# A change to a kernel

A Trainium2 kernel in Tile. Each change is traced through the code before it is run; then its result is given, and at the end why.

## The inputs

The reference program's inputs, by name, type and shape:

~~~text
x: float32 [2, 256, 64, 64]
L0_conv_w_qkv: float32 [768, 256]
L0_conv_w_proj: float32 [256, 256]
L1_conv_g_w: float32 [256, 256]
L1_conv_g_b: float32 [256]
L1_conv_theta_w: float32 [64, 64]
L1_conv_theta_b: float32 [64]
L1_conv_phi_w: float32 [64, 192]
L1_conv_phi_b: float32 [64]
L1_conv_W_w: float32 [256, 256]
L1_conv_W_b: float32 [256]
L1_conv_bn_gamma: float32 [256]
L1_conv_bn_beta: float32 [256]
L1_conv_bn_mean: float32 [256]
L1_conv_bn_var: float32 [256]
~~~

## The kernel

This version passes the check below.

~~~python
import math
from contextlib import ExitStack
import concourse.bass as bass
import concourse.tile as tile
from concourse import mybir
from concourse._compat import with_exitstack
from concourse.masks import make_identity
F32 = mybir.dt.float32
BF16 = mybir.dt.bfloat16
AF = mybir.ActivationFunctionType
ALU = mybir.AluOpType
AX = mybir.AxisListType
B, C, HH, WW = 2, 256, 64, 64
N = HH * WW
HEADS, D = 8, 32
QH = 4
QUADS = HEADS // QH
CM = C // 4
M = N // 4
P = 128
NC = C // P
NB = 512
NI = N // NB
NJ = N // P
EPS = 1e-5
G_B, W_B, GAMMA, BETA, MEAN, VAR, THETA_B, PHI_B = 0, 2, 4, 6, 8, 10, 12, 13
NPAR = 14
@with_exitstack
def conv_attention(
    ctx: ExitStack,
    tc: tile.TileContext,
    x: bass.AP,
    wqk: bass.AP,
    wv: bass.AP,
    wproj: bass.AP,
    gw: bass.AP,
    ww: bass.AP,
    thetaw: bass.AP,
    phiw: bass.AP,
    params: bass.AP,
    out: bass.AP,
):
    nc = tc.nc
    scale = 1.0 / math.sqrt(D)
    const = ctx.enter_context(tc.tile_pool(name="const", bufs=1))
    big = ctx.enter_context(tc.tile_pool(name="big", bufs=1))
    xs = ctx.enter_context(tc.tile_pool(name="xs", bufs=2))
    qkv = ctx.enter_context(tc.tile_pool(name="qkv", bufs=2))
    work = ctx.enter_context(tc.tile_pool(name="work", bufs=2))
    probs = ctx.enter_context(tc.tile_pool(name="probs", bufs=8))
    ps_s = ctx.enter_context(tc.tile_pool(name="ps_s", bufs=2, space=bass.MemoryType.PSUM))
    ps_m = ctx.enter_context(tc.tile_pool(name="ps_m", bufs=4, space=bass.MemoryType.PSUM))
    def scores(name):
        return ps_s.tile([P, 2, NB], F32, tag="s", name=name)
    def scratch(name):
        return ps_m.tile([P, NB], F32, tag="m", name=name)
    wqk_sb = const.tile([P, NC, QUADS, 2, P], F32, name="wqk_sb")
    wv_sb = const.tile([P, NC, C], F32, name="wv_sb")
    wproj_sb = const.tile([P, NC, C], F32, name="wproj_sb")
    gw_sb = const.tile([P, NC, C], F32, name="gw_sb")
    ww_sb = const.tile([P, NC, C], F32, name="ww_sb")
    theta_w = const.tile([CM, 2 * CM], F32, name="theta_w")
    phi_w = const.tile([P, NC, 2 * CM], F32, name="phi_w")
    par = const.tile([P, NPAR], F32, name="par")
    def load_x(b, i, name):
        t = xs.tile([P, NC, NB], F32, tag="x", name=f"x_{name}_{b}_{i}")
        nc.sync.dma_start(
            out=t, in_=x[b].rearrange("(o p) n -> p o n", p=P)[:, :, bass.ts(i, NB)]
        )
        return t
    nc.scalar.dma_start(out=wqk_sb, in_=wqk.rearrange("(o p) a t m -> p o a t m", p=P))
    nc.scalar.dma_start(out=wv_sb, in_=wv.rearrange("(o p) m -> p o m", p=P))
    nc.scalar.dma_start(out=wproj_sb, in_=wproj.rearrange("(o p) m -> p o m", p=P))
    nc.scalar.dma_start(out=gw_sb, in_=gw.rearrange("(o p) m -> p o m", p=P))
    nc.scalar.dma_start(out=ww_sb, in_=ww.rearrange("(o p) m -> p o m", p=P))
    nc.scalar.dma_start(out=theta_w, in_=thetaw)
    nc.scalar.dma_start(out=par, in_=params)
    nc.gpsimd.memset(phi_w[0:CM, 0, :], 0.0)
    nc.scalar.dma_start(out=phi_w[CM:P, 0, :], in_=phiw[0 : P - CM, :])
    nc.scalar.dma_start(out=phi_w[:, 1, :], in_=phiw[P - CM :, :])
    ident = const.tile([P, P], F32, name="ident")
    make_identity(nc, ident)
    ident_b = const.tile([P, P], BF16, name="ident_b")
    nc.vector.tensor_copy(ident_b, ident)
    ones = const.tile([P, P], F32, name="ones")
    nc.gpsimd.memset(ones, 1.0)
    ones_b = const.tile([P, P], BF16, name="ones_b")
    nc.vector.tensor_copy(ones_b, ones)
    bn_scale = const.tile([P, NC], F32, name="bn_scale")
    bn_shift = const.tile([P, NC], F32, name="bn_shift")
    nc.vector.tensor_scalar_add(bn_scale, par[:, VAR : VAR + NC], EPS)
    nc.scalar.activation(bn_scale, bn_scale, AF.Sqrt)
    nc.vector.reciprocal(bn_scale, bn_scale)
    nc.vector.tensor_mul(bn_scale, bn_scale, par[:, GAMMA : GAMMA + NC])
    nc.vector.tensor_sub(bn_shift, par[:, W_B : W_B + NC], par[:, MEAN : MEAN + NC])
    nc.vector.tensor_mul(bn_shift, bn_shift, bn_scale)
    nc.vector.tensor_add(bn_shift, bn_shift, par[:, BETA : BETA + NC])
    terms = [const.tile([P, NB // P, QH, D], BF16, name=f"terms_{i}") for i in range(2)]
    for t in terms:
        nc.gpsimd.memset(t, 0.0)
    def negate(name, n, neg):
        t = terms[n % 2]
        rest = work.tile([P, NB // P, QH], F32, tag="rest", name=f"rest_{name}")
        nc.gpsimd.tensor_copy(t[:, :, :, 0], neg)
        nc.gpsimd.tensor_sub(rest, neg, t[:, :, :, 0])
        nc.gpsimd.tensor_copy(t[:, :, :, 1], rest)
        nc.gpsimd.tensor_sub(rest, rest, t[:, :, :, 1])
        nc.gpsimd.tensor_copy(t[:, :, :, 2], rest)
        def rows():
            pt = scratch(f"pt_{name}")
            for j in range(NB // P):
                nc.tensor.matmul(
                    pt[:, bass.ts(j, P)],
                    t[:, j].rearrange("p h d -> p (h d)"),
                    ident_b,
                    start=True,
                    stop=True,
                )
            to = work.tile([P, NB], BF16, tag="rows", name=f"rows_{name}")
            nc.scalar.copy(to, pt)
            return to
        return rows
    def prepare(b, qd, done):
        n = f"{b}_{qd}"
        bank = scratch if b or qd >= QUADS else lambda name: scores(name)[:, 0, :]
        q = qkv.tile([P, N], F32, tag="q", name=f"q_{n}")
        k = qkv.tile([P, N], F32, tag="k", name=f"k_{n}")
        v = qkv.tile([P, NJ, QH, D], F32, tag="v", name=f"v_{n}")
        done[:] = [q, k, v]
        for i in range(NI):
            cols = bass.ts(i, NB)
            xc = load_x(b, i, f"qkv{qd}")
            for t, to in enumerate((q, k)):
                pq = bank(f"pq_{n}_{i}_{t}")
                for c in range(NC):
                    nc.tensor.matmul(
                        pq, wqk_sb[:, c, qd, t, :], xc[:, c, :], start=(c == 0), stop=(c == NC - 1)
                    )
                nc.scalar.copy(to[:, cols], pq)
                yield
            pv = bank(f"pv_{n}_{i}")
            for j in range(NB // P):
                for c in range(NC):
                    nc.tensor.matmul(
                        pv[:, bass.ts(j, P)],
                        xc[:, c, bass.ts(j, P)],
                        wv_sb[:, c, bass.ts(qd, P)],
                        start=(c == 0),
                        stop=(c == NC - 1),
                    )
            nc.scalar.copy(v[:, bass.ts(i, NB // P)].rearrange("p j h d -> p (j h d)"), pv)
            yield
    reduced = None
    def maxima(b, qd, i, q, k, n, done):
        nonlocal reduced
        part = work.tile([P, NB // P, QH, NI], F32, tag="part", name=f"part_{b}_{qd}_{i}")
        for j in range(NI):
            for g in range(NB // P):
                for pair in (1, 0):
                    for h in (2 * pair, 2 * pair + 1):
                        ps = scratch(f"ps_{b}_{qd}_{i}_{g}_{j}_{h}")
                        nc.tensor.matmul(
                            ps,
                            q[bass.ts(h, D), bass.ds(i * NB + g * P, P)],
                            k[bass.ts(h, D), bass.ts(j, NB)],
                            start=True,
                            stop=True,
                        )
                        reduced = nc.vector.tensor_reduce(
                            part[:, g, h, j : j + 1], ps, AX.X, ALU.max
                        )
                    yield
        neg = work.tile([P, NB // P, QH], F32, tag="neg", name=f"neg_{b}_{qd}_{i}")
        nc.vector.tensor_reduce(neg, part, AX.X, ALU.max, negate=True)
        done.append(negate(f"{b}_{qd}_{i}", n, neg))
    QUAD = [(b, qd) for b in range(B) for qd in range(QUADS)]
    made = {w: [] for w in QUAD}
    steps = {w: prepare(*w, made[w]) for w in QUAD}
    rows = []
    def all_maxima():
        for w in QUAD:
            if w != QUAD[0]:
                for _ in steps[w]:
                    pass
            for i in range(NI):
                yield from maxima(*w, i, *made[w][:2], len(rows), rows)
    maxes = all_maxima()
    def advance(steps, n=1):
        for _ in range(n):
            next(steps, None)
    seen = set()
    def make_rows():
        for i, r in enumerate(rows):
            if callable(r):
                if i in seen:
                    rows[i] = r()
                seen.add(i)
    def attend(b, y):
        class Block:
            def __init__(self, qd, i):
                self.n, self.qd, self.i = f"{b}_{qd}_{i}", qd, i
                self.q, self.k, self.v = made[b, qd]
                self.rows = QUAD.index((b, qd)) * NI + i
                self.num = None
                self.sums = {}
        def score(s, pair, blk, j):
            for t in range(2):
                h = 2 * pair + t
                nc.tensor.matmul(
                    s[:, t, :],
                    blk.k[bass.ts(h, D), bass.ts(j, P)],
                    blk.q[bass.ts(h, D), bass.ts(blk.i, NB)],
                    start=False,
                    stop=True,
                )
        def subtract(s, pair, blk):
            for t in range(2):
                h = 2 * pair + t
                nc.tensor.matmul(
                    s[:, t, :],
                    ones_b[bass.ts(h, D), :],
                    rows[blk.rows][bass.ts(h, D), :],
                    start=True,
                    stop=False,
                )
        def exponentials(s, pair, blk, j):
            p = probs.tile([P, 2, NB], F32, tag="p", name=f"p_{blk.n}_{j}_{pair}")
            nc.scalar.activation(p, s, AF.Exp, scale=scale)
            return p
        def weigh(two):
            blk, j, _ = two[0]
            w = scratch(f"w_{blk.n}_{j}")
            for n, (_, j, p) in enumerate(two):
                for h in range(QH):
                    nc.tensor.matmul(
                        w[bass.ts(h, D), :],
                        blk.v[:, j, h, :],
                        p[h // 2][:, h % 2, :],
                        start=(n == 0),
                        stop=(n == 1),
                    )
            if blk.num is None:
                blk.num = work.tile([P, NB], F32, tag="num", name=f"num_{blk.n}")
                nc.scalar.copy(blk.num, w)
            else:
                nc.vector.tensor_add(blk.num, blk.num, w)
        def add(blk, j, p):
            if j == 0:
                blk.sums[0] = p[0]
            else:
                total = blk.sums[0]
                if j == 1:
                    blk.sums[0] = work.tile(
                        [P, 2, NB], F32, tag="sum0", name=f"sum0_{blk.n}", bufs=1
                    )
                nc.gpsimd.tensor_add(blk.sums[0], total, p[0])
            n = 1 + j % 2
            if j < 2:
                blk.sums[n] = work.tile(
                    [P, 2, NB], F32, tag=f"sum{n}", name=f"sum{n}_{blk.n}", bufs=1
                )
                nc.sync.dma_start(out=blk.sums[n], in_=p[1])
            else:
                nc.gpsimd.dma_start(out=blk.sums[n], in_=p[1], accum_op=ALU.add)
        def normalize(blk, two):
            den = scratch(f"den_{blk.n}")
            last = [p for _, _, p in two]
            for n in range(4):
                for h in range(QH):
                    pair = h // 2
                    mine = [p[pair] for p in last]
                    mine += [blk.sums[0]] if pair == 0 else [blk.sums[1], blk.sums[2]]
                    if n < len(mine):
                        nc.tensor.matmul(
                            den[bass.ts(h, D), :],
                            ones[:, :D],
                            mine[n][:, h % 2, :],
                            start=(n == 0),
                            stop=(n == len(mine) - 1),
                        )
            r = work.tile([P, NB], F32, tag="r", name=f"r_{blk.n}", bufs=1)
            nc.scalar.copy(r, den)
            yield
            for c in range(8):
                cols = bass.ts(c, NB // 8)
                with tc.issue_after(reduced.ins):
                    nc.vector.reciprocal(r[:, cols], r[:, cols])
                yield
            nc.gpsimd.tensor_mul(y[:, blk.qd, bass.ts(blk.i, NB)], blk.num, r)
        waiting = []
        normal = iter(())
        def between(behind):
            nonlocal normal
            if waiting:
                two, waiting[:] = waiting[:2], waiting[2:]
                weigh(two)
                if two[1][1] == NJ - 1:
                    normal = normalize(two[0][0], two)
            advance(normal)
            make_rows()
            advance(behind)
        for qd in range(QUADS):
            later = QUAD[QUAD.index((b, qd)) + 1 :]
            behind = steps[later[0]] if later else iter(())
            for i in range(NI):
                blk = Block(qd, i)
                for j in range(NJ):
                    p = []
                    for pair in range(2):
                        s = scores(f"s_{blk.n}_{j}_{pair}")
                        subtract(s, pair, blk)
                        advance(maxes)
                        score(s, pair, blk, j)
                        p.append(exponentials(s, pair, blk, j))
                    if j < NJ - 2:
                        add(blk, j, p)
                    if j % 2 == 0:
                        between(behind if j % 4 == 0 else iter(()))
                    else:
                        advance(normal)
                    waiting.append((blk, j, p))
        between(iter(()))
        for _ in normal:
            pass
    def project(b, y):
        for i in range(NI):
            cols = bass.ts(i, NB)
            xc = load_x(b, i, "res")
            s = scores(f"proj_{b}_{i}")
            for o in range(NC):
                for c in range(NC):
                    nc.tensor.matmul(
                        s[:, o, :],
                        wproj_sb[:, c, bass.ts(o, P)],
                        y[:, c, cols],
                        start=(c == 0),
                        stop=(c == NC - 1),
                    )
            nc.vector.tensor_add(y[:, :, cols], s, xc)
    def pooled(ap):
        return ap.rearrange("p (r a w b) -> p r w a b", a=2, w=WW // 2, b=2)
    def non_local(b, y):
        theta = qkv.tile([P, N], F32, tag="q", name=f"theta_{b}")
        kv = qkv.tile([P, M + NC * M], F32, tag="k", name=f"kv_{b}")
        phi = kv[:, :M]
        wg = kv[:, M:].rearrange("p (m o) -> p m o", o=C)
        g = qkv.tile([P, NC, M], F32, tag="v", name=f"g_{b}")
        for i in range(NI):
            cols, small = bass.ts(i, NB), bass.ts(i, NB // 4)
            s = scores(f"tp_{b}_{i}")
            nc.tensor.matmul(s[:, 0, :], theta_w, y[:CM, 0, cols], start=True, stop=True)
            for c in range(NC):
                nc.tensor.matmul(
                    s[:, 1, :], phi_w[:, c, :], y[:, c, cols], start=(c == 0), stop=(c == NC - 1)
                )
            nc.scalar.activation(
                theta[:, cols], s[:, 0, :], AF.Identity, bias=par[:, THETA_B : THETA_B + 1]
            )
            nc.vector.tensor_reduce(
                phi[:, small].rearrange("p (r w) -> p r w", w=WW // 2),
                pooled(s[:, 1, :]),
                AX.XY,
                ALU.max,
            )
            nc.vector.tensor_scalar_add(
                phi[:, small], phi[:, small], par[:, PHI_B : PHI_B + 1]
            )
            s = scores(f"g_{b}_{i}")
            for o in range(NC):
                for c in range(NC):
                    nc.tensor.matmul(
                        s[:, o, :],
                        gw_sb[:, c, bass.ts(o, P)],
                        y[:, c, cols],
                        start=(c == 0),
                        stop=(c == NC - 1),
                    )
                nc.vector.tensor_reduce(
                    g[:, o, small].rearrange("p (r w) -> p r w", w=WW // 2),
                    pooled(s[:, o, :]),
                    AX.XY,
                    ALU.max,
                )
                nc.vector.tensor_scalar_add(
                    g[:, o, small], g[:, o, small], par[:, G_B + o : G_B + o + 1]
                )
        for t in range(M // P // 2):
            a = scratch(f"wg_{b}_{t}")
            for j in range(2):
                for c in range(NC):
                    nc.tensor.matmul(
                        a[:, bass.ts(j, C)],
                        g[:, c, bass.ts(2 * t + j, P)],
                        ww_sb[:, c, :],
                        start=(c == 0),
                        stop=(c == NC - 1),
                    )
            nc.scalar.copy(
                wg[:, bass.ts(t, 2), :].rearrange("p m o -> p (m o)"), a
            )
        ready = []
        def maxima1():
            for i in range(NI):
                neg = work.tile([P, NB // P, QH], F32, tag="neg1", name=f"neg1_{b}_{i}")
                nc.gpsimd.memset(neg, 0.0)
                for g in range(NB // P):
                    f = scores(f"f_{b}_{i}_{g}")
                    for h in range(2):
                        half = bass.ts(h, CM)
                        nc.tensor.matmul(
                            f[:, h, :],
                            theta[half, bass.ds(i * NB + g * P, P)],
                            phi[half, bass.ts(h, NB)],
                            start=True,
                            stop=True,
                        )
                    nc.vector.tensor_reduce(neg[:, g, 0:1], f, AX.XY, ALU.max, negate=True)
                    if g < NB // P - 1:
                        yield
                nc.vector.tensor_copy(neg[:, :, 2], neg[:, :, 0])
                ready.append(negate(f"l1_{b}_{i}", i, neg))
                yield
        maxes1 = maxima1()
        dst = out[b].rearrange("(o p) n -> p o n", p=P)
        last = M // P // 2 - 1
        acc, waiting = {}, None
        def weigh(i, t, p):
            if t == 0:
                acc[i] = [scratch(f"y_{b}_{i}_0"), scratch(f"y_{b}_{i}_1")]
                acc[i].append(p)
            else:
                total = probs.tile([P, 2, NB], F32, tag="p", name=f"sum_{b}_{i}_{t}")
                nc.gpsimd.tensor_add(total, acc[i][NC], p)
                acc[i][NC] = total
            for j in range(2):
                edge = dict(start=(t == 0 and j == 0), stop=(t == last and j == 1))
                for o in range(NC):
                    nc.tensor.matmul(
                        acc[i][o], wg[:, 2 * t + j, bass.ts(o, P)], p[:, j, :], **edge
                    )
            if t == last:
                finish.append(i)
        finish = []
        def result(i):
            cols = bass.ts(i, NB)
            den = scratch(f"den1_{b}_{i}")
            for j in range(2):
                nc.tensor.matmul(
                    den, ones, acc[i][NC][:, j, :], start=(j == 0), stop=(j == 1)
                )
            r = work.tile([P, NB], F32, tag="r", name=f"r1_{b}_{i}", bufs=1)
            z = probs.tile([P, NC, NB], F32, tag="p", name=f"z_{b}_{i}")
            nc.vector.reciprocal(r, den)
            for o in range(NC):
                nc.vector.scalar_tensor_tensor(
                    z[:, o, :], acc[i][o], bn_scale[:, o : o + 1], r, ALU.mult, ALU.mult
                )
                nc.vector.scalar_tensor_tensor(
                    z[:, o, :], z[:, o, :], bn_shift[:, o : o + 1], y[:, o, cols], ALU.add, ALU.add
                )
            nc.sync.dma_start(out=dst[:, :, cols], in_=z)
        advance(maxes1, NB // P + 2)
        later = ready[0]()
        for i in range(NI):
            rows = later
            for t in range(last + 1):
                s = scores(f"f2_{b}_{i}_{t}")
                for h in range(2):
                    half = bass.ts(h, CM)
                    nc.tensor.matmul(
                        s[:, h, :],
                        phi[half, bass.ts(2 * t + h, P)],
                        theta[half, bass.ts(i, NB)],
                        start=True,
                        stop=False,
                    )
                for h in range(2):
                    half = bass.ts(h, CM)
                    nc.tensor.matmul(
                        s[:, h, :], ones_b[half, :], rows[half, :], start=False, stop=True
                    )
                p = probs.tile([P, 2, NB], F32, tag="p", name=f"p1_{b}_{i}_{t}")
                nc.scalar.activation(p, s, AF.Exp)
                if waiting is not None:
                    weigh(*waiting)
                waiting = (i, t, p)
                if finish:
                    result(finish.pop())
                if t == last and i + 1 < NI:
                    later = ready[i + 1]()
                advance(maxes1)
        weigh(*waiting)
        result(finish.pop())
    LEAD = 4
    for i in range(NI + 1):
        for n in range(3 * QUADS):
            advance(steps[QUAD[n % QUADS]])
            if i > 0 and n % 3 != 1:
                advance(maxes, QH // 2)
    advance(maxes)
    make_rows()
    advance(maxes, 2 * LEAD - 1)
    make_rows()
    for b in range(B):
        y = big.tile([P, NC, N], F32, tag="y", name=f"y{b}")
        attend(b, y)
        project(b, y)
        non_local(b, y)
_OUT = (B, C, HH, WW)
def _layouts(i):
    import numpy as np
    def t(w):
        return np.ascontiguousarray(np.asarray(w).T)
    def channels(v):
        v = np.asarray(v)
        if v.shape[0] < P:
            v = np.tile(v, P // v.shape[0])
        return v.reshape(-1, P).T
    wt = t(i["L0_conv_w_qkv"])
    q, k = (wt[:, s * C : (s + 1) * C].reshape(C, QUADS, P) for s in range(2))
    names = ["g_b", "W_b", "bn_gamma", "bn_beta", "bn_mean", "bn_var", "theta_b", "phi_b"]
    return {
        "x": np.ascontiguousarray(i["x"]).reshape(B, C, N),
        "wqk": np.ascontiguousarray(np.stack([q, k], axis=2)),
        "wv": np.ascontiguousarray(wt[:, 2 * C :]),
        "wproj": t(i["L0_conv_w_proj"]),
        "gw": t(i["L1_conv_g_w"]),
        "ww": t(i["L1_conv_W_w"]),
        "thetaw": np.tile(t(i["L1_conv_theta_w"]), (1, 2)),
        "phiw": np.tile(t(i["L1_conv_phi_w"]), (1, 2)),
        "params": np.ascontiguousarray(
            np.concatenate([channels(i["L1_conv_" + n]) for n in names], axis=1)
        ),
    }
def kernel(**inputs):
    import concourse.bacc as bacc
    from concourse.bass_utils import run_bass_kernel_spmd
    nc = bacc.Bacc("TRN2", target_bir_lowering=False, num_devices=1)
    arrays, args = {}, []
    for name, a in _layouts(inputs).items():
        arrays[f"in_{name}_dram"] = a
        args.append(
            nc.dram_tensor(
                f"in_{name}_dram", a.shape, mybir.dt.from_np(a.dtype), kind="ExternalInput"
            ).ap()
        )
    args.append(nc.dram_tensor("out_0_dram", (B, C, N), F32, kind="ExternalOutput").ap())
    with tile.TileContext(nc) as tc:
        conv_attention(tc, *args)
    r = run_bass_kernel_spmd(nc, [arrays], core_ids=[0])
    return r.results[0]["out_0_dram"].reshape(_OUT)
~~~

## The check

Each version is built for the chip and then run in the instruction-level simulator with its race detector on. The run must end, and the outputs must be finite and agree with the reference within bounds. A version can fail by a data race, a semaphore race, a deadlock, NaN or inf, wrong values, a read of memory that it has not written, or a refusal by the build. The simulator fills memory that was never written with NaN and refuses most reads of bytes that still belong to an earlier tile. Tile gives a tile its slot at its first write; tiles of one tag take their slots in the order in which the code first writes them, while other ready work may be reordered; a deadlock over slots is found when the kernel is built. The race detector takes semaphore waits and drains, with what follows from them, as order. Queue order serves between TensorE's matmuls and transposes, except in the row-tile case below; on another engine it does not order a compute instruction's write after an earlier compute instruction's read, whatever the distance. It also counts as data races, when nothing orders them, two engines on one PSUM bank and 32-partition quadrant, reads included; two matmuls from different row tiles of one tiling mode into one bank and quadrant; and two Pool instructions in which different Q7 cores both read or both write the same 16 partitions, the cores being counted from each operand's start partition. A wait on an engine's compute instruction covers its earlier compute instructions. Most reads of SBUF or PSUM bytes last written under another tensor's name are refused, padding included.

## Change 1, to the kernel above

~~~diff
--- before.py
+++ after.py
@@ -42,18 +42,23 @@
 ):
     nc = tc.nc
     scale = 1.0 / math.sqrt(D)
+    ONES, TWOS = 8, 5
     const = ctx.enter_context(tc.tile_pool(name="const", bufs=1))
     big = ctx.enter_context(tc.tile_pool(name="big", bufs=1))
     xs = ctx.enter_context(tc.tile_pool(name="xs", bufs=2))
     qkv = ctx.enter_context(tc.tile_pool(name="qkv", bufs=2))
     work = ctx.enter_context(tc.tile_pool(name="work", bufs=2))
-    probs = ctx.enter_context(tc.tile_pool(name="probs", bufs=8))
+    probs = ctx.enter_context(tc.tile_pool(name="probs", bufs=1))
     ps_s = ctx.enter_context(tc.tile_pool(name="ps_s", bufs=2, space=bass.MemoryType.PSUM))
     ps_m = ctx.enter_context(tc.tile_pool(name="ps_m", bufs=4, space=bass.MemoryType.PSUM))
     def scores(name):
         return ps_s.tile([P, 2, NB], F32, tag="s", name=name)
     def scratch(name):
         return ps_m.tile([P, NB], F32, tag="m", name=name)
+    def single(name):
+        return probs.tile([P, 2, NB], F32, tag="one", name=name, bufs=ONES)
+    def double(name):
+        return probs.tile([P, 2, 2, NB], F32, tag="two", name=name, bufs=TWOS)
     wqk_sb = const.tile([P, NC, QUADS, 2, P], F32, name="wqk_sb")
     wv_sb = const.tile([P, NC, C], F32, name="wv_sb")
     wproj_sb = const.tile([P, NC, C], F32, name="wproj_sb")
@@ -78,7 +83,7 @@
     nc.gpsimd.memset(phi_w[0:CM, 0, :], 0.0)
     nc.scalar.dma_start(out=phi_w[CM:P, 0, :], in_=phiw[0 : P - CM, :])
     nc.scalar.dma_start(out=phi_w[:, 1, :], in_=phiw[P - CM :, :])
-    ident = const.tile([P, P], F32, name="ident")
+    ident = work.tile([P, P], F32, tag="r", name="ident", bufs=1)
     make_identity(nc, ident)
     ident_b = const.tile([P, P], BF16, name="ident_b")
     nc.vector.tensor_copy(ident_b, ident)
@@ -120,49 +125,65 @@
             nc.scalar.copy(to, pt)
             return to
         return rows
-    def prepare(b, qd, done):
-        n = f"{b}_{qd}"
-        bank = scratch if b or qd >= QUADS else lambda name: scores(name)[:, 0, :]
-        q = qkv.tile([P, N], F32, tag="q", name=f"q_{n}")
-        k = qkv.tile([P, N], F32, tag="k", name=f"k_{n}")
-        v = qkv.tile([P, NJ, QH, D], F32, tag="v", name=f"v_{n}")
-        done[:] = [q, k, v]
-        for i in range(NI):
-            cols = bass.ts(i, NB)
-            xc = load_x(b, i, f"qkv{qd}")
-            for t, to in enumerate((q, k)):
-                pq = bank(f"pq_{n}_{i}_{t}")
-                for c in range(NC):
-                    nc.tensor.matmul(
-                        pq, wqk_sb[:, c, qd, t, :], xc[:, c, :], start=(c == 0), stop=(c == NC - 1)
-                    )
-                nc.scalar.copy(to[:, cols], pq)
-                yield
-            pv = bank(f"pv_{n}_{i}")
+    QUAD = [(b, qd) for b in range(B) for qd in range(QUADS)]
+    q, k, v = {}, {}, {}
+    held = {}
+    def make(what, n, i):
+        b, qd = QUAD[n]
+        if held.get("x") != (b, i):
+            held["x"] = (b, i)
+            held["t"] = load_x(b, i, f"{what}{qd}")
+        xc = held["t"]
+        name = f"{what}_{b}_{qd}_{i}"
+        pq = scratch(name) if attending else scores(name)[:, 0, :]
+        if what == "v":
+            if i == 0:
+                v[n] = qkv.tile([P, NJ, QH, D], F32, tag="v", name=f"v_{n}")
             for j in range(NB // P):
                 for c in range(NC):
                     nc.tensor.matmul(
-                        pv[:, bass.ts(j, P)],
+                        pq[:, bass.ts(j, P)],
                         xc[:, c, bass.ts(j, P)],
                         wv_sb[:, c, bass.ts(qd, P)],
                         start=(c == 0),
                         stop=(c == NC - 1),
                     )
-            nc.scalar.copy(v[:, bass.ts(i, NB // P)].rearrange("p j h d -> p (j h d)"), pv)
-            yield
+            nc.scalar.copy(v[n][:, bass.ts(i, NB // P)].rearrange("p j h d -> p (j h d)"), pq)
+            return
+        for c in range(NC):
+            nc.tensor.matmul(
+                pq,
+                wqk_sb[:, c, qd, 0 if what == "q" else 1, :],
+                xc[:, c, :],
+                start=(c == 0),
+                stop=(c == NC - 1),
+            )
+        if what == "q":
+            to = q[n, i] = qkv.tile([P, NB], F32, tag="q", name=f"q_{n}_{i}", bufs=3)
+        else:
+            if i == 0:
+                k[n] = qkv.tile([P, N], F32, tag="k", name=f"k_{n}")
+            to = k[n][:, bass.ts(i, NB)]
+        nc.scalar.copy(to, pq)
+    def during(n, i):
+        if i < NI - 2:
+            return [("q", n, i + 2), ("k", n + 1, i), ("v", n + 1, i)]
+        if i == NI - 2:
+            return [("k", n + 1, i), ("k", n + 1, i + 1), ("q", n + 1, 0)]
+        return [("v", n + 1, i - 1), ("v", n + 1, i), ("q", n + 1, 1)]
     reduced = None
-    def maxima(b, qd, i, q, k, n, done):
+    def maxima(n, i):
         nonlocal reduced
-        part = work.tile([P, NB // P, QH, NI], F32, tag="part", name=f"part_{b}_{qd}_{i}")
+        part = work.tile([P, NB // P, QH, NI], F32, tag="part", name=f"part_{n}_{i}", bufs=1)
         for j in range(NI):
             for g in range(NB // P):
                 for pair in (1, 0):
                     for h in (2 * pair, 2 * pair + 1):
-                        ps = scratch(f"ps_{b}_{qd}_{i}_{g}_{j}_{h}")
+                        ps = scratch(f"ps_{n}_{i}_{g}_{j}_{h}")
                         nc.tensor.matmul(
                             ps,
-                            q[bass.ts(h, D), bass.ds(i * NB + g * P, P)],
-                            k[bass.ts(h, D), bass.ts(j, NB)],
+                            q[n, i][bass.ts(h, D), bass.ts(g, P)],
+                            k[n][bass.ts(h, D), bass.ts(j, NB)],
                             start=True,
                             stop=True,
                         )
@@ -170,20 +191,14 @@
                             part[:, g, h, j : j + 1], ps, AX.X, ALU.max
                         )
                     yield
-        neg = work.tile([P, NB // P, QH], F32, tag="neg", name=f"neg_{b}_{qd}_{i}")
+        neg = work.tile([P, NB // P, QH], F32, tag="neg", name=f"neg_{n}_{i}")
         nc.vector.tensor_reduce(neg, part, AX.X, ALU.max, negate=True)
-        done.append(negate(f"{b}_{qd}_{i}", n, neg))
-    QUAD = [(b, qd) for b in range(B) for qd in range(QUADS)]
-    made = {w: [] for w in QUAD}
-    steps = {w: prepare(*w, made[w]) for w in QUAD}
+        rows.append(negate(f"{n}_{i}", len(rows), neg))
     rows = []
     def all_maxima():
-        for w in QUAD:
-            if w != QUAD[0]:
-                for _ in steps[w]:
-                    pass
+        for n in range(len(QUAD)):
             for i in range(NI):
-                yield from maxima(*w, i, *made[w][:2], len(rows), rows)
+                yield from maxima(n, i)
     maxes = all_maxima()
     def advance(steps, n=1):
         for _ in range(n):
@@ -198,18 +213,19 @@
     def attend(b, y):
         class Block:
             def __init__(self, qd, i):
-                self.n, self.qd, self.i = f"{b}_{qd}_{i}", qd, i
-                self.q, self.k, self.v = made[b, qd]
-                self.rows = QUAD.index((b, qd)) * NI + i
+                self.n, self.qd, self.i = QUAD.index((b, qd)), qd, i
+                self.name = f"{b}_{qd}_{i}"
+                self.rows = self.n * NI + i
                 self.num = None
                 self.sums = {}
+                self.last = []
         def score(s, pair, blk, j):
             for t in range(2):
                 h = 2 * pair + t
                 nc.tensor.matmul(
                     s[:, t, :],
-                    blk.k[bass.ts(h, D), bass.ts(j, P)],
-                    blk.q[bass.ts(h, D), bass.ts(blk.i, NB)],
+                    k[blk.n][bass.ts(h, D), bass.ts(j, P)],
+                    q[blk.n, blk.i][bass.ts(h, D), :],
                     start=False,
                     stop=True,
                 )
@@ -223,62 +239,58 @@
                     start=True,
                     stop=False,
                 )
-        def exponentials(s, pair, blk, j):
-            p = probs.tile([P, 2, NB], F32, tag="p", name=f"p_{blk.n}_{j}_{pair}")
-            nc.scalar.activation(p, s, AF.Exp, scale=scale)
-            return p
         def weigh(two):
             blk, j, _ = two[0]
-            w = scratch(f"w_{blk.n}_{j}")
+            w = scratch(f"w_{blk.name}_{j}")
             for n, (_, j, p) in enumerate(two):
                 for h in range(QH):
                     nc.tensor.matmul(
                         w[bass.ts(h, D), :],
-                        blk.v[:, j, h, :],
+                        v[blk.n][:, j, h, :],
                         p[h // 2][:, h % 2, :],
                         start=(n == 0),
                         stop=(n == 1),
                     )
             if blk.num is None:
-                blk.num = work.tile([P, NB], F32, tag="num", name=f"num_{blk.n}")
+                blk.num = work.tile([P, NB], F32, tag="num", name=f"num_{blk.name}")
                 nc.scalar.copy(blk.num, w)
             else:
                 nc.vector.tensor_add(blk.num, blk.num, w)
-        def add(blk, j, p):
+        DIRECT = 2
+        def add(blk, j, p, two):
             if j == 0:
                 blk.sums[0] = p[0]
-            else:
+            elif j < NJ - DIRECT:
                 total = blk.sums[0]
                 if j == 1:
-                    blk.sums[0] = work.tile(
-                        [P, 2, NB], F32, tag="sum0", name=f"sum0_{blk.n}", bufs=1
-                    )
+                    blk.sums[0] = single(f"sum_{blk.name}")
                 nc.gpsimd.tensor_add(blk.sums[0], total, p[0])
-            n = 1 + j % 2
-            if j < 2:
-                blk.sums[n] = work.tile(
-                    [P, 2, NB], F32, tag=f"sum{n}", name=f"sum{n}_{blk.n}", bufs=1
-                )
-                nc.sync.dma_start(out=blk.sums[n], in_=p[1])
             else:
-                nc.gpsimd.dma_start(out=blk.sums[n], in_=p[1], accum_op=ALU.add)
-        def normalize(blk, two):
-            den = scratch(f"den_{blk.n}")
-            last = [p for _, _, p in two]
-            for n in range(4):
+                blk.last.append(p[0])
+            if j % 2:
+                n = 1 + j // 2 % 2
+                if j < 4:
+                    blk.sums[n] = two
+                else:
+                    nc.gpsimd.dma_start(out=blk.sums[n], in_=two, accum_op=ALU.add)
+        def normalize(blk):
+            den = scratch(f"den_{blk.name}")
+            mine = [
+                [blk.sums[0], *blk.last],
+                [blk.sums[n][:, j] for j in range(2) for n in (1, 2)],
+            ]
+            for n in range(max(map(len, mine))):
                 for h in range(QH):
-                    pair = h // 2
-                    mine = [p[pair] for p in last]
-                    mine += [blk.sums[0]] if pair == 0 else [blk.sums[1], blk.sums[2]]
-                    if n < len(mine):
+                    those = mine[h // 2]
+                    if n < len(those):
                         nc.tensor.matmul(
                             den[bass.ts(h, D), :],
                             ones[:, :D],
-                            mine[n][:, h % 2, :],
+                            those[n][:, h % 2, :],
                             start=(n == 0),
-                            stop=(n == len(mine) - 1),
+                            stop=(n == len(those) - 1),
                         )
-            r = work.tile([P, NB], F32, tag="r", name=f"r_{blk.n}", bufs=1)
+            r = work.tile([P, NB], F32, tag="r", name=f"r_{blk.name}", bufs=1)
             nc.scalar.copy(r, den)
             yield
             for c in range(8):
@@ -287,43 +299,42 @@
                     nc.vector.reciprocal(r[:, cols], r[:, cols])
                 yield
             nc.gpsimd.tensor_mul(y[:, blk.qd, bass.ts(blk.i, NB)], blk.num, r)
-        waiting = []
-        normal = iter(())
-        def between(behind):
-            nonlocal normal
-            if waiting:
-                two, waiting[:] = waiting[:2], waiting[2:]
-                weigh(two)
-                if two[1][1] == NJ - 1:
-                    normal = normalize(two[0][0], two)
-            advance(normal)
-            make_rows()
-            advance(behind)
+        waiting, normal = [], iter(())
         for qd in range(QUADS):
-            later = QUAD[QUAD.index((b, qd)) + 1 :]
-            behind = steps[later[0]] if later else iter(())
             for i in range(NI):
                 blk = Block(qd, i)
+                items = [x for x in during(blk.n, i) if x[1] < len(QUAD)]
                 for j in range(NJ):
-                    p = []
+                    if j % 2 == 0:
+                        two = double(f"p_{blk.name}_{j}_1")
+                    p = [single(f"p_{blk.name}_{j}_0"), two[:, j % 2]]
                     for pair in range(2):
-                        s = scores(f"s_{blk.n}_{j}_{pair}")
+                        s = scores(f"s_{blk.name}_{j}_{pair}")
                         subtract(s, pair, blk)
                         advance(maxes)
                         score(s, pair, blk, j)
-                        p.append(exponentials(s, pair, blk, j))
-                    if j < NJ - 2:
-                        add(blk, j, p)
+                        nc.scalar.activation(p[pair], s, AF.Exp, scale=scale)
+                    add(blk, j, p, two)
                     if j % 2 == 0:
-                        between(behind if j % 4 == 0 else iter(()))
-                    else:
+                        if waiting:
+                            weigh(waiting)
+                            if waiting[1][1] == NJ - 1:
+                                normal = normalize(waiting[1][0])
+                        if not waiting or j:
+                            make_rows()
+                        waiting = []
+                    elif j % 8 == 3 and j > 8 and items:
+                        make(*items.pop(0))
+                    if j >= AFTER:
                         advance(normal)
                     waiting.append((blk, j, p))
-        between(iter(()))
-        for _ in normal:
-            pass
-    def project(b, y):
+        weigh(waiting)
+        return normalize(blk)
+    def project(b, y, normal):
         for i in range(NI):
+            if i == NI // 2:
+                for _ in normal:
+                    pass
             cols = bass.ts(i, NB)
             xc = load_x(b, i, "res")
             s = scores(f"proj_{b}_{i}")
@@ -340,7 +351,8 @@
     def pooled(ap):
         return ap.rearrange("p (r a w b) -> p r w a b", a=2, w=WW // 2, b=2)
     def non_local(b, y):
-        theta = qkv.tile([P, N], F32, tag="q", name=f"theta_{b}")
+        theta = [double(f"theta_{b}_{t}") for t in range(2)]
+        theta = [t[:, a, c, :] for t in theta for a in range(2) for c in range(2)]
         kv = qkv.tile([P, M + NC * M], F32, tag="k", name=f"kv_{b}")
         phi = kv[:, :M]
         wg = kv[:, M:].rearrange("p (m o) -> p m o", o=C)
@@ -354,7 +366,7 @@
                     s[:, 1, :], phi_w[:, c, :], y[:, c, cols], start=(c == 0), stop=(c == NC - 1)
                 )
             nc.scalar.activation(
-                theta[:, cols], s[:, 0, :], AF.Identity, bias=par[:, THETA_B : THETA_B + 1]
+                theta[i], s[:, 0, :], AF.Identity, bias=par[:, THETA_B : THETA_B + 1]
             )
             nc.vector.tensor_reduce(
                 phi[:, small].rearrange("p (r w) -> p r w", w=WW // 2),
@@ -409,7 +421,7 @@
                         half = bass.ts(h, CM)
                         nc.tensor.matmul(
                             f[:, h, :],
-                            theta[half, bass.ds(i * NB + g * P, P)],
+                            theta[i][half, bass.ts(g, P)],
                             phi[half, bass.ts(h, NB)],
                             start=True,
                             stop=True,
@@ -429,9 +441,7 @@
                 acc[i] = [scratch(f"y_{b}_{i}_0"), scratch(f"y_{b}_{i}_1")]
                 acc[i].append(p)
             else:
-                total = probs.tile([P, 2, NB], F32, tag="p", name=f"sum_{b}_{i}_{t}")
-                nc.gpsimd.tensor_add(total, acc[i][NC], p)
-                acc[i][NC] = total
+                nc.gpsimd.tensor_add(acc[i][NC], acc[i][NC], p)
             for j in range(2):
                 edge = dict(start=(t == 0 and j == 0), stop=(t == last and j == 1))
                 for o in range(NC):
@@ -443,13 +453,13 @@
         finish = []
         def result(i):
             cols = bass.ts(i, NB)
+            z = single(f"z_{b}_{i}")
             den = scratch(f"den1_{b}_{i}")
             for j in range(2):
                 nc.tensor.matmul(
                     den, ones, acc[i][NC][:, j, :], start=(j == 0), stop=(j == 1)
                 )
             r = work.tile([P, NB], F32, tag="r", name=f"r1_{b}_{i}", bufs=1)
-            z = probs.tile([P, NC, NB], F32, tag="p", name=f"z_{b}_{i}")
             nc.vector.reciprocal(r, den)
             for o in range(NC):
                 nc.vector.scalar_tensor_tensor(
@@ -470,7 +480,7 @@
                     nc.tensor.matmul(
                         s[:, h, :],
                         phi[half, bass.ts(2 * t + h, P)],
-                        theta[half, bass.ts(i, NB)],
+                        theta[i][half, :],
                         start=True,
                         stop=False,
                     )
@@ -479,7 +489,7 @@
                     nc.tensor.matmul(
                         s[:, h, :], ones_b[half, :], rows[half, :], start=False, stop=True
                     )
-                p = probs.tile([P, 2, NB], F32, tag="p", name=f"p1_{b}_{i}_{t}")
+                p = single(f"p1_{b}_{i}_{t}")
                 nc.scalar.activation(p, s, AF.Exp)
                 if waiting is not None:
                     weigh(*waiting)
@@ -492,19 +502,24 @@
         weigh(*waiting)
         result(finish.pop())
     LEAD = 4
+    AFTER = 5
+    attending = False
     for i in range(NI + 1):
-        for n in range(3 * QUADS):
-            advance(steps[QUAD[n % QUADS]])
-            if i > 0 and n % 3 != 1:
-                advance(maxes, QH // 2)
+        items = [(what, 0, i) for what in "kqv" if i < (2 if what == "q" else NI)]
+        if i == NI:
+            advance(maxes, 8)
+        for n, item in enumerate(items):
+            make(*item)
+            if i > 0 and n < 2:
+                advance(maxes, 4)
     advance(maxes)
     make_rows()
     advance(maxes, 2 * LEAD - 1)
     make_rows()
+    attending = True
     for b in range(B):
         y = big.tile([P, NC, N], F32, tag="y", name=f"y{b}")
-        attend(b, y)
-        project(b, y)
+        project(b, y, attend(b, y))
         non_local(b, y)
 _OUT = (B, C, HH, WW)
 def _layouts(i):
~~~

### Trace

1. The hunks, in order.
- Pools: `ONES, TWOS = 8, 5`. `probs` now has tag "one" (`[P, 2, NB]`, 4096 B, 8 slots) and tag "two" (`[P, 2, 2, NB]`, 8192 B, 5 slots).
- `ident` moves to the `work` tag "r".
- `prepare` becomes `make(what, n, i)`, with a cached x tile in `held`. q is one `[P, NB]` tile per block with 3 slots; k and v stay whole, with 2 slots each. `during` gives the schedule.
- `part` drops to 1 slot. `maxima` and `all_maxima` index by quad number.
- In `attend`, exponentials go into `single` and half of a `double`. `add` and `normalize` sum differently: sum0/1/2 are gone, and accumulate DMAs move whole doubles. The generator of the last block is returned.
- `project` drains that generator at `i == NI // 2`.
- `non_local`: theta is eight slices of two doubles, `acc[i][NC]` is added in place, and z and p1 are singles.
- The start-up loop is new, and `attending` picks the PSUM pool.

2. Does SBUF still fit?
- const: 4096 + 4×2048 + 512 + 1024 + 64 (par) + 256 + 512 + 256 + 2×32 (bn) + 2048 = 17024, with small tiles rounded to 32 B.
- big 32768. xs 8192.
- qkv: 3×2048 + 2×16384 + 2×16384 = 71680. kv is 12288 B and g is 8192 B, both under 16384.
- work: rest 128, rows 2048, part 512, neg 128, neg1 128, num 4096, r 2048, in all 9088.
- probs: 32768 + 40960 = 73728.
- The sum is 212480. The Trainium skill's SBUF page gives 224 − 16 = about 208 KiB, or 212992. That leaves 512 B. The earlier version comes to 211456 by the same count. It fits, though narrowly: any unseen reserve above 512 B would break it.

3. Is `ident` dead before r is written? `make_identity` writes it and `tensor_copy(ident_b, ident)` is its only reader; `negate` uses `ident_b`. The first r comes in block 0's `normalize`. Each r is written in full by `nc.scalar.copy(r, den)` before it is read. Closed.

4. Start-up.
- i=0 makes k, q and v block 0. i=1 makes k1, advances 4, makes q1, advances 4, then makes v1. i=2..7 make k and v with 8 advances each, and i=8 gives 8 more.
- `maxima(0,0)` has 8×4×2 = 64 yields, 8 per k block. At start-up step i it works on k block i−1, which is written.
- `advance(maxes)` finishes the neg, appends rows[0] and enters `maxima(0,1)`, which needs `q[0,1]`, made at i=1. Seven more advances bring the count to 72. The second `make_rows` makes rows[0]. Closed.

5. Are q and k made before `maxima` wants them?
- Block m takes 64 advances from count 72+64m. Count 64(m+2)+1 is its 57th advance, at j=28.
- Items go out when `j % 8 == 3 and j > 8`, so at j=11, 19, 27, all odd. For i<6, q(i+2) goes at j=11. For i=6, q(n+1,0) goes at j=27 after k6 and k7. For i=7, q(n+1,1) goes at j=27. All come before j=28.
- k[n+1] blocks 0..5 come in blocks 0..5 and blocks 6, 7 in block 6. v 6 and 7 come in block 7, before quad n+1 starts.
- In quad 3, `x[1] < len(QUAD)` leaves only q(3,2..7). Closed.

6. Do the q, k, v and x slots suffice?
- While q[m+2] is written, q[m] and q[m+1] live and q[m−1] was last read by block m−1: three.
- k[n+1] starts at j=19 of block (n,0), after k[n−1] is dead. v[n−1] is last read by `weigh` at j=0 at the latest, and v[n+1] starts at j=27.
- Across batch 0's `non_local`, k[2] and v[2] hold one slot each and kv and g take the others.
- Can `held` give wrong x data? Its key is (b,i), and x depends only on that. After q(2,1) the key is (1,1); the next make is q(2,2), which loads again. No held tile is used across `project`. Closed.

7. Rows and `part`.
- The neg for block m+1 is appended at j=28 of block m. `make_rows` at j=28 marks it and at j=30 makes it, before the next block's `subtract`. Skipping `make_rows` at j=0 costs nothing.
- For the last quad, step 257 runs the final neg, since the generator continues past its last yield.
- `part` is read by the neg reduce before `maxima` m+1 writes a new one, so one slot is enough, even half filled across `non_local`. Closed.

8. Sums.
- Pair 0: j=0 takes p[0], j=1..29 are added, and j=30, 31 go to `last`.
- Pair 1: j=1 gives sums[1]=double(0,1) and j=3 gives sums[2]=double(2,3). j=5 accumulates into 1, j=7 into 2, and j=31 (31//2%2=1) into 2. All 16 doubles count once.
- `normalize` sums 3 operands for pair 0 and 4 for pair 1, with stop at each own length.
- Does the accumulate spoil a probability before `weigh` reads it? (0,1) is weighed at j=2 and (2,3) at j=4, ahead of the writes at j=5 and 7. These are ordinary tile dependencies, so semaphores order them. Successive accumulates into one double touch the same tile and wait on each other, as the Trainium skill's DMA page demands for accumulating DMAs.
- The operand is fp32 both sides, issued from gpsimd, with 2048 elements per partition. The same page gives 2048 as the CCE maximum, so it is at the bound and not over.

9. Slot deadlock in the doubles? `normalize` is first advanced at j=5. Before it, sums[1] and sums[2] of the old block and the doubles of j=0, 2, 4 live: exactly 5. The old (30,31) double is freed by its DMA and the `weigh` at j=0, neither of which needs a later slot. j=6 comes after the den matmuls. It closes, with no slack.

10. And in the singles? The old block keeps sum, p30 and p31: 3. At the start of j=2 the new sum, p0, p1 and p2 make 7. At j=4, the new sum, p2, p3 and p4 make 7. At j=0, a late p28 or p29 is gone since `weigh` at j=30. Eight are enough.

11. `normalize` takes 10 advances, j=5..14: den, eight reciprocals, then the multiply into y. num has 2 slots: the old one until j=14, the new from j=2. The last generator is drained before i=4 of `project`. It writes y[:, 1] columns of block 7, read only at i=7; i=0..3 read blocks already normalized. y is complete.

12. `non_local`.
- Theta order t, a, c gives slice 4t+2a+c = i. Two doubles of five are held, and the attention doubles are dead by then.
- The in-place add of t=1 comes after t=0's matmuls read `p[:, j, :]`; Tile orders the write after that PE read, and the values are those before the add.
- Singles: acc, previous p, current p and z, under 8.

13. PSUM. Scores still give each row tile its own bank within `s`. The den writes column quadrants with K=128 and one start per quadrant. `make` uses one scratch bank in attention and `scores(name)[:, 0, :]` before it. GpSimd touches only SBUF. Closed.

14. Weighing: no data, order or slot fault was found. The riskiest new access is the accumulate into a double that also holds probabilities, closed by `weigh(waiting)` at j=2 and j=4 before the DMA at j=5. The remaining doubts are the 512 B of SBUF room and the exact count of five doubles. The forecast is a pass.

Verdict before the run: it passes the check (chance of passing: 84 in 100).

### Result

The version passed the check. It also gave the right result on a Trainium2 chip.

## Why change 1 passed

A near version was refused by the build:

~~~text
ValueError: Not enough space for pool "probs" with 72 kb per partition, max_allocated=0 in MemoryType.SB. There was 69.34375 kb per partition left
  Pool allocated at kernel.py:51
  line 564, in kernel: conv_attention(tc, *args)
~~~

From that version to this one:

~~~diff
--- before.py
+++ after.py
@@ -84,5 +84,5 @@
     nc.scalar.dma_start(out=phi_w[CM:P, 0, :], in_=phiw[0 : P - CM, :])
     nc.scalar.dma_start(out=phi_w[:, 1, :], in_=phiw[P - CM :, :])
-    ident = const.tile([P, P], F32, name="ident")
+    ident = work.tile([P, P], F32, tag="r", name="ident", bufs=1)
     make_identity(nc, ident)
     ident_b = const.tile([P, P], BF16, name="ident_b")
@@ -160,5 +160,5 @@
             )
         if what == "q":
-            to = q[n, i] = qkv.tile([P, NB], F32, tag="q", name=f"q_{n}_{i}", bufs=4)
+            to = q[n, i] = qkv.tile([P, NB], F32, tag="q", name=f"q_{n}_{i}", bufs=3)
         else:
             if i == 0:
@@ -175,5 +175,5 @@
     def maxima(n, i):
         nonlocal reduced
-        part = work.tile([P, NB // P, QH, NI], F32, tag="part", name=f"part_{n}_{i}")
+        part = work.tile([P, NB // P, QH, NI], F32, tag="part", name=f"part_{n}_{i}", bufs=1)
         for j in range(NI):
             for g in range(NB // P):
~~~

The tightest place was SBUF space. `single` takes 8×4096 B and `double` 5×8192 B, so `probs` needs 73728 B, the 72 kb of the message. The other pools here take 17024 (const) + 32768 (big) + 8192 (xs) + 71680 (qkv) + 9088 (work) = 138752 B.

The near version kept `ident` in `const` (512 B more), a fourth q slot (2048 B) and a second `part` slot (512 B): 3072 B more. Its message says 69.34375 kb were left, 71008 B, so it was 2720 B short. All three savings are needed, because q with either 512 B saving gives only 2560. Together they leave 74080 B for 73728, a margin of 352 B. The rule, pools must fit per partition, comes from the message.

The savings are safe. `ident` is last read by `tensor_copy(ident_b, ident)`, before any other r tile. q[m+2] is written after q[m-1] is done. `part` is read by the neg reduce before the next block writes it. The kernel before the change holds 211456 B by the same count, within the implied 212832.

The trace in hindsight. The forecast was right. Step 2 decided it, with steps 3, 6 and 7 closing the reuse.

False:
- Step 2, "That leaves 512 B": the near message implies a limit of 212832, so 352 B. Step 14 repeats "512 B of SBUF room". The skill's about 208 KiB is 160 B above that limit; what takes them is not printed.
- Step 3, "Each r is written in full by `nc.scalar.copy(r, den)`": r1 in `result` is written by `nc.vector.reciprocal(r, den)`, still in full.
- Step 7, "step 257 runs the final neg": 4×8×64 = 2048, so advance 2049, or 513 within the last quad.

Step 2's rounding of small tiles was assumed. The pass settles the space doubt and the five doubles for the build; the chip result was right too.

To carry over. When a change retunes pool slots close to the SBUF limit, add up every pool in bytes and leave room for a small unprinted reserve. For each slot taken away to make it fit, find the last read of the old tile before the next first write.
